# A change to a kernel

A Trainium2 kernel in raw Bass. Each change is traced through the code before it is run; then its result is given, and at the end why.

## The inputs

From the reference program:

~~~python
kernel_name = 'mk_adaln_ffn_d2_seqx_r4_7b3b1c'
~~~

The reference program's inputs, by name, type and shape:

~~~text
x: float32 [2, 1024, 256]
cond_64: float32 [2, 64]
mask_BxS_bf1: bool [2, 1024]
L0_cond_wt: float32 [8, 256]
L0_cond_wg: float32 [8, 64]
L0_cond_w_gate: float32 [8, 256, 128]
L0_cond_w_up: float32 [8, 256, 128]
L0_cond_w_down: float32 [8, 128, 256]
L0_cond_sw_gate: float32 [256, 256]
L0_cond_sw_up: float32 [256, 256]
L0_cond_sw_down: float32 [256, 256]
L0_ffn_router_w: float32 [8, 256]
L0_ffn_expert_gate: float32 [8, 256, 512]
L0_ffn_expert_up: float32 [8, 256, 512]
L0_ffn_expert_down: float32 [8, 512, 256]
L0_ffn_shared_gate: float32 [256, 512]
L0_ffn_shared_up: float32 [256, 512]
L0_ffn_shared_down: float32 [512, 256]
L1_cond_g_norm: float32 [256]
L1_cond_Wq: float32 [256, 1024]
L1_cond_Wkv: float32 [256, 128]
L1_cond_q_scale: float32 [64]
L1_cond_k_scale: float32 [64]
L1_cond_null_attn_bias: float32 [16]
L1_cond_w0: float32 [1, 256]
L1_cond_b0: float32 [256]
L1_cond_g0: float32 [256]
L1_cond_w1: float32 [256, 256]
L1_cond_b1: float32 [256]
L1_cond_g1: float32 [256]
L1_cond_w2: float32 [256, 16]
L1_cond_b2: float32 [16]
L1_cond_Wout: float32 [1024, 256]
L1_cond_g_out: float32 [256]
L1_ffn_Wr: float32 [256, 8]
L1_ffn_W1: float32 [8, 256, 1024]
L1_ffn_W2: float32 [8, 1024, 256]
~~~

## The kernel

This version passes the check below. Parts that the changes do not touch are left out, as marked.

~~~python
import numpy as np
import concourse.bass as bass
from concourse import mybir
from contextlib import ExitStack
F32 = mybir.dt.float32
BF16 = mybir.dt.bfloat16
I32 = mybir.dt.int32
U8 = mybir.dt.uint8
U32 = mybir.dt.uint32
ALU = mybir.AluOpType
ACT = mybir.ActivationFunctionType
AX = mybir.AxisListType.X
P = 128
BATCH, SEQ, D = 2, 1024, 256
TOK = BATCH * SEQ
KT = D // P
NT = TOK // P
BLK = 512
NB = TOK // BLK
TPB = BLK // P
E = 8
HEADS, DH = 16, 64
NCH = HEADS * DH // P
NQ = SEQ // P
HG = 4
NHG = HEADS // HG
UNITS = NQ * NHG
CAP = 640
BITS = 30
NEG = -1.0e30
LROW = P - 1 + SEQ
# ... lines 32 to 38 stand in the diff
SB = 256
MOE = [dict(mt=1, sh=2, pair=True, top=2), dict(mt=4, sh=4, pair=True, top=1),
       dict(mt=8, sh=0, pair=False, top=2)]
NBLK = [TOK * m["top"] // SB + E - 1 for m in MOE[:2]]
# ... lines 43 to 52 left out
def steps_of(l):
    blocks = NBLK[l] if l < 2 else E * len(ETILES)
    return NB * MOE[l]["sh"] + blocks * MOE[l]["mt"]
def build(nc, A):
    ctx = ExitStack()
    with ctx:
        def sb(name, shape, dt=F32):
            return ctx.enter_context(nc.sbuf_tensor(name, shape, dt))
        def sem(name):
            return ctx.enter_context(nc.semaphore(name))
# ... lines 63 to 65 left out
        wbuf = [sb(f"wbuf{i}", [P, 4096]) for i in range(2)]
        wsh = sb("wsh", [P, 3072])
        small = sb("small", [P, 2048])
        TA = sb("TA", [P, HEADS * SEQ])
        PB = sb("PB", [P, 8192])
# ... lines 71 to 73 left out
        vcur = sb("vcur", [P, NQ * (DH + 1)])
# ... lines 75 to 84 left out
        ps = ctx.enter_context(nc.psum_tensor("ps", [P, 8 * BLK], F32))
        def bank(i, n=BLK):
            return ps[:, i * BLK:i * BLK + n]
        ident = cst[:, C_ID:C_ID + P]
        meanm = cst[:, C_MEAN:C_MEAN + P]
        b64 = cst[:, C_B64:C_B64 + P]
        sel2 = cst[:, C_SEL:C_SEL + 2]
        wdesc = cst[:, C_WD:C_WD + E]
        eps = cst[:, C_EPS:C_EPS + 1]
        def pr(name, k=None):
            a, b = PAR[name]
            return par[:, a:b] if k is None else par[:, a + k:a + k + 1]
        def sm(at, n):
            return small[:, at:at + n]
# ... lines 99 to 106 left out
        nblk, eblk = sm(824, 8), sm(832, 8)
        ebase = sm(840, 8)
        thr, cand = sm(896, 8), sm(904, 8)
        cnt, take = sm(912, 8), sm(920, 8)
        cmpb = sb("cmpb", [P, P], BF16)
        stdc, rstd = sm(928, 4), sm(932, 4)
# ... lines 113 to 126 stand in the diff
        xb = [TA[:, 12288 + i * 768:12288 + (i + 1) * 768].rearrange("p (k t) -> p k t", k=KT) for i in range(2)]
        rin = [TA[:, 13824 + i * 768:13824 + (i + 1) * 768].rearrange("p (t d) -> p t d", t=3) for i in range(2)]
        got = [[TA[:, 15360 + (i * 2 + c) * D:15360 + (i * 2 + c + 1) * D] for c in range(2)] for i in range(2)]
        gs = [PB[:, i * BLK:(i + 1) * BLK] for i in range(2)]
        hb = [PB[:, 1024 + i * BLK:1024 + (i + 1) * BLK] for i in range(2)]
        yrow = [PB[:, 2048 + i * 768:2048 + (i + 1) * 768].rearrange("p (t d) -> p t d", t=3) for i in range(2)]
# ... lines 133 to 137 left out
        lsrc = PB[:, 2048:3072].rearrange("p (k t) -> p k t", k=KT)
        lout = PB[:, 3072:4096].rearrange("p (k t) -> p k t", k=KT)
        lrev = lsrc
        posr = PB[:, 4096:5120]
# ... lines 142 to 161 stand in the diff
        d_d = nc.dram_tensor("attn_den", (HEADS, TOK), F32, kind="Internal").ap()
# ... lines 163 to 168 stand in the diff
        wsh_in = sem("wsh_in")
        ln_src, ln_mean, ln_xc, ln_sq = sem("ln_src"), sem("ln_mean"), sem("ln_xc"), sem("ln_sq")
        ln_var, ln_std, ln_rstd, ln_bc, ln_out = (sem("ln_var"), sem("ln_std"), sem("ln_rstd"), sem("ln_bc"),
                                                  sem("ln_out"))
        silu_done, w1_done, w2_done, rows_done, rows_out = (sem("silu_done"), sem("w1_done"), sem("w2_done"),
                                                            sem("rows_done"), sem("rows_out"))
        logits_done, top_diff, top_exp = sem("logits_done"), sem("top_diff"), sem("top_exp")
        ge_ready, ge_count = sem("ge_ready"), sem("ge_count")
        tie_ready, tie_count = sem("tie_ready"), sem("tie_count")
        rank_ready, rank_count = sem("rank_ready"), sem("rank_count")
# ... lines 179 to 188 stand in the diff
        qkv_w_in, wout_in = sem("qkv_w_in"), sem("wout_in")
        q_mm, q_copied, q_sq, q_n2, q_std, q_rn, q_rb, q_norm = (
            sem("q_mm"), sem("q_copied"), sem("q_sq"), sem("q_n2"), sem("q_std"), sem("q_rn"), sem("q_rb"),
            sem("q_norm"))
        q_out = [sem("q_out0"), sem("q_out1")]
        v_mm, v_done, lrev_done = sem("v_mm"), sem("v_done"), sem("lrev_done")
        nk_sq, nk_mm, nk_std, nk_done = sem("nk_sq"), sem("nk_mm"), sem("nk_std"), sem("nk_done")
        toep_in = sem("toep_in")
        kv_cur = sem("kv_cur")
# ... lines 198 to 208 stand in the diff
        y_out = sem("y_out")
        LN_REL, LN_QKV, LN_PROJ = 0, 4, 8
        class Blocks:
            def __init__(self, l):
# ... lines 213 to 225 left out
        def groups(qt):
            n = qt + 1
            return [(a, min(a + 4, n)) for a in range(0, n, 4)]
        EV, _e = [], 0
        for qt in range(NQ):
            EV.append(_e)
            _e += NHG * 2 * len(groups(qt))
        EV_B = _e
        TR_B = 2 * EV_B
        def tr_index(u, h, g):
# ... lines 236 to 241 stand in the diff
            qt, hg = divmod(u, NHG)
            n = len(groups(qt))
            return EV[qt] + hg * 2 * n + (h * n + g) // 2
        @block.sync
        def _(sp):
            for dst, src in ((cst[:, :], A["cst"]), (par[:, :], A["par"]), (xT[:, :, :], A["xT"]),
                             (wrt, A["wrt"]), (wg[0:64, :], A["wg"]), (cond[0:64, :], A["condT"]),
                             (mask8[:, :], A["mask"]), (bits[:, :], A["bits"])):
                sp.dma_start(dst, src).then_inc(const_in, 16)
            sp.dma_start(rows, A["xrows"]).then_inc(rows_in, 16)
            for dst, src in ((posr, A["posr"]), (w1sb, A["w1"]), (w2sb, A["w2"])):
                sp.dma_start(dst, src).then_inc(relw_in, 16)
            sp.wait_ge(pool_init, 3)
            for l in range(3):
                n = SLOTS[l] // P
                sp.dma_start(xs_d[l][0:SLOTS[l], :].rearrange("(p n) d -> p n d", n=n),
                             zrow.unsqueeze(1).broadcast_to((P, n, D))).then_inc(zeroed, 16)
            def shared_weights(l):
                sp.dma_start(wsh[:, 0:wcols(MOE[l]["sh"], True)], A[f"wsh{l}"]).then_inc(wsh_in, 16)
            def blocks(l):
# ... lines 262 to 276 left out
                def store(it, k, n):
                    b = bl.blocks[k]
                    sp.wait_ge(m["yrow"], n + 1)
# ... lines 280 to 288 left out
                sp.wait_ge(m["put"], 16 * NT * MOE[l]["top"])
# ... lines 290 to 296 left out
                def step(it, k, n):
                    sp.wait_ge(m["bt"], n - 1)
                    load(it, k)
                    if bl.blocks[k]["fresh"]:
                        sp.wait_ge(m["down"], (n - (1 if l < 2 else 2)) * mt + ss)
# ... lines 302 to 313 left out
                else:
                    for k in (2, 3):
                        sp.wait_ge(m["bt"], k - 1)
# ... lines 317 to 326 left out
            sp.dma_start(l_d, lrow).then_inc(rows_out, 16)
            shared_weights(1)
            blocks(1)
# ... lines 330 to 337 stand in the diff
                    sp.wait_ge(q_norm, n + 1)
                    sp.dma_start(q_d[:, c, b * BLK:(b + 1) * BLK], qout[c % 2]).then_inc(q_out[c % 2], 16)
# ... lines 340 to 348 stand in the diff
                    sp.dma_start(qtile[qt % 2][:, :, :], q_d[:, :, bass.ds(b * SEQ + qt * P, P)])\
                      .then_inc(q_in[qt % 2], 16)
                sp.wait_ge(kv_cur, b + 1)
                load_q(0)
                load_q(1)
                for u in range(UNITS):
                    qt, hg = divmod(u, NHG)
                    if hg == 0 and 1 <= qt < NQ - 1:
                        sp.wait_ge(sim_done, (b * UNITS + qt * NHG) * HG)
                        load_q(qt + 1)
                    sp.wait_ge(o_copied, b * UNITS + u + 1)
                    sp.dma_start(o_d[:, hg * 2:hg * 2 + 2, bass.ds(b * SEQ + qt * P, P)], obuf[u % 2][:, :, :])\
                      .then_inc(o_out[u % 2], 16)
                    sp.dma_start(d_d[hg * HG:(hg + 1) * HG, bass.ds(b * SEQ + qt * P, P)],
                                 dbuf[u % 2][DH:DH + 1, :].rearrange("a (h q) -> a h q", h=HG))\
                      .then_inc(o_out[u % 2], 16)
                for i in range(2):
# ... lines 366 to 374 stand in the diff
                    for j in range(2):
                        sp.dma_start(rden[j][par_ * 64:par_ * 64 + 64, :, :],
                                     bass.AP(r_d.tensor, (par_ + 8 * j) * TOK + b * BLK,
                                             [[0, 64], [2 * TOK, 4], [1, BLK]])).then_inc(ab_in[b % 2], 16)
            load_ab(0)
            for b in range(1, NB):
                sp.wait_ge(proj_mm, b)
                load_ab(b)
            sp.wait_ge(proj_mm, NB)
            blocks(2)
            sp.wait_ge(M[2]["acc"], NB)
            sp.dma_start(A["out"], xT[:, :, :]).then_inc(y_out, 16)
            sp.wait_ge(y_out, 16)
        @block.tensor
        def _(pe):
            mm = nc.tensor.matmul
# ... lines 391 to 438 left out
            def shared_pe(l, raw):
                m, sh = M[l], MOE[l]["sh"]
                prev = None
                def down(n, mi, s):
# ... lines 443 to 461 left out
            def blocks_pe(l):
                m, bl, mt, pair = M[l], BL[l], MOE[l]["mt"], MOE[l]["pair"]
                ybank = (4, 5) if l < 2 else (4, 5, 2)
                def turn(it, n0, s0, nblk):
# ... lines 466 to 473 left out
                    def down(k, mi, s):
# ... lines 475 to 547 left out
            pe.wait_ge(M[1]["acc"], NB)
            pe.wait_ge(qkv_w_in, 48)
            for b in range(NB):
# ... lines 551 to 558 left out
                for c in range(9):
                    n = b * 9 + c
                    if n >= 2:
                        pe.wait_ge(q_copied, n - 1)
# ... lines 563 to 583 left out
                pe.wait_ge(q_rnT, b + 1)
                for c in range(9):
                    n = b * 9 + c
                    if n >= 2:
# ... lines 588 to 596 stand in the diff
                    if hg == 0:
                        pe.wait_ge(q_in[qt % 2], (b * (NQ // 2) + qt // 2 + 1) * 16)
                    for c in range(2):
                        last = mm(bank(7)[:, 2 * c:2 * c + 2], qtile[qt % 2][:, hg * 2 + c, :], knull,
                                  start=True, stop=True)
                    last.then_inc(null_mm, 1)
# ... lines 603 to 608 stand in the diff
                            last = mm(ps[:, (h % 2) * 2 * BLK + f:(h % 2) * 2 * BLK + f + w],
                                      qtile[qt % 2][base:base + 64, hg * 2 + h // 2, :], kcur[base:base + 64, SEQ - nk + f:SEQ - nk + f + w],
                                      start=True, stop=True)
                        last.then_inc(sim_done, 1)
                pe.wait_ge(kv_cur, b + 1)
                sims(0)
                for u in range(UNITS):
                    qt, hg = divmod(u, NHG)
                    n = 0
                    done = []
# ... lines 619 to 629 stand in the diff
                            n += 1
                    if u + 1 < UNITS:
                        sims(u + 1)
                    for e in range(2):
                        pe.wait_ge(evac[e], b * EV_B + EV[qt] + (hg + 1) * 2 * len(groups(qt)))
# ... lines 635 to 651 stand in the diff
            logits_pe(2, aT)
            rows_pe(2, aT)
            with pe.Fori(0, BITS) as i:
                pe.wait_ge(ge_ready, i + 1)
                mm(bank(7)[:, 0:P], ones_bf[:, :], cmpb[:, :], start=True, stop=True).then_inc(ge_count, 1)
# ... lines 657 to 664 left out
        def _(act):
            fn = nc.scalar.activation
            def ln_act(i):
                act.wait_ge(ln_xc, i + 1)
                fn(sq, xc, ACT.Square).then_inc(ln_sq, 1)
                act.wait_ge(ln_var, i + 1)
                fn(stdc, bank(1)[:, 0:TPB], ACT.Sqrt, bias=eps).then_inc(ln_std, 1)
            def rows_act(l):
# ... lines 673 to 675 left out
                for t in range(NT):
                    act.wait_ge(m["rowt"], t // 2 + 1)
# ... lines 678 to 682 left out
                    ins.then_inc(m["rows"], 1)
            def moe_act(l):
                m, bl, mt, sh, pair = M[l], BL[l], MOE[l]["mt"], MOE[l]["sh"], MOE[l]["pair"]
                f = (ACT.Copy, ACT.Silu, ACT.Relu)[l]
                def steps(s0, sizes):
                    for s, n in enumerate(sizes):
                        act.wait_ge(m["gu"], s0 + s + 1)
                        if pair:
                            if s >= 2:
                                act.wait_ge(m["h"], s0 + s - 1)
                            fn(gs[s % 2][:, 0:n], bank(s % 2, n), f).then_inc(m["act"], 1)
                        else:
                            if s >= 2:
                                act.wait_ge(m["down"], s0 + s - 1)
                            fn(hb[s % 2][:, 0:n], bank(s % 2, n), f).then_inc(m["h"], 1)
# ... lines 698 to 705 left out
            for b in range(2):
                for i in range(2):
                    ln_act(LN_REL + 2 * b + i)
                    act.wait_ge(ln_out, LN_REL + 2 * b + i + 1)
                    fn(lout, lout, ACT.Silu).then_inc(silu_done, 1)
            act.wait_ge(nk_mm, 1)
            fn(kn2, bank(6)[:, 0:1], ACT.Sqrt).then_inc(nk_std, 1)
            def top_act(l):
                act.wait_ge(top_diff, l + 1)
                if l == 0:
                    fn(W2c, Zc, ACT.Exp).then_inc(top_exp, 1)
                elif l == 1:
                    fn(W2c, Zc, ACT.Exp, scale=-1.0).then_inc(top_exp, 1)
                else:
                    fn(R4, R4, ACT.Exp).then_inc(top_exp, 1)
# ... lines 721 to 725 left out
            for b in range(NB):
                ln_act(LN_QKV + b)
                for c in range(9):
                    n = b * 9 + c
# ... lines 730 to 736 stand in the diff
                act.wait_ge(q_n2, b + 1)
                fn(n2s, bank(5)[:, 0:72], ACT.Sqrt).then_inc(q_std, 1)
                act.wait_ge(q_tr, b + 1)
                fn(rnT, bank(5)[0:18, :], ACT.Copy).then_inc(q_rnT, 1)
            with act.Fori(0, BATCH) as b:
                ub = b * UNITS
                def exps(u):
                    qt, hg = divmod(u, NHG)
                    for h in range(HG):
                        act.wait_ge(added, (ub + u) * HG + h + 1)
# ... lines 747 to 755 stand in the diff
                    for h in range(HG):
                        for g, (k0, k1) in enumerate(groups(qt)):
# ... lines 758 to 768 stand in the diff
                    last = fn(lsrc[:, k, :], bank(3 + k), ACT.Copy)
                last.then_inc(ln_src, 1)
                ln_act(LN_PROJ + b)
# ... lines 772 to 775 left out
        def _(pool):
# ... lines 777 to 780 left out
            def put_rows(l):
                m = M[l]
                pool.wait_ge(m["slots"], 1)
# ... lines 784 to 786 left out
                for t in range(NT):
                    if l:
                        pool.wait_ge(m["rows"], t + 1)
                    for c in range(MOE[l]["top"]):
                        nc.gpsimd.indirect_dma_start(
                            out=xs_d[l][:, :], out_offset=bass.IndirectOffsetOnAxis(ap=put_i[:, c * NT + t:c * NT + t + 1], axis=0),
                            in_=rows[:, t, :], in_offset=None).then_inc(m["put"], 16)
            def get_rows(l):
                m, n = M[l], BL[l].total
                pool.wait_ge(m["out0"], 16 * ((n + 1) // 2 + 1))
                pool.wait_ge(m["out1"], 16 * (n // 2 + 1))
                for t in range(NT):
                    if t >= 2:
                        pool.wait_ge(m["mixt"], t - 1)
# ... lines 801 to 807 left out
                get_rows(l)
            for b in range(NB):
                pool.wait_ge(ln_out, LN_QKV + b + 1)
# ... lines 811 to 825 stand in the diff
        def _(dve):
            v = nc.vector
            chain = [0]
            def link(ins):
                chain[0] += 1
                ins.then_inc(dchain, 1)
                dve.wait_ge(dchain, chain[0])
            def ln_dve(i, src, dst, g):
# ... lines 834 to 837 left out
                v.reciprocal(rstd, stdc).then_inc(ln_rstd, 1)
# ... lines 839 to 845 left out
            for b in range(2):
# ... lines 847 to 849 left out
                    last = v.tensor_scalar(lsrc[:, k, :], posr[:, b * BLK:(b + 1) * BLK], pr("w0", k), pr("b0", k),
                                           ALU.mult, ALU.add)
# ... lines 852 to 859 left out
                v.tensor_scalar(lrow[:, P - 1 + b * BLK:P - 1 + (b + 1) * BLK], bank(5)[0:HEADS, :], par[0:HEADS, PAR["b2"][0]:PAR["b2"][1]],
                                None, ALU.add).then_inc(rows_done, 1)
            v.memset(lrow[:, 0:P - 1], NEG).then_inc(rows_done, 1)
            v.tensor_tensor(kn1, pr("nk"), pr("nk"), ALU.mult).then_inc(nk_sq, 1)
            link(v.tensor_scalar(qs8, pr("qs"), 8.0, None, ALU.mult))
            link(v.tensor_copy(maskf, mask8[:, :]))
            dve.wait_ge(nk_std, 1)
            link(v.tensor_scalar(kn2, kn2, 1e-12, None, ALU.max))
            link(v.reciprocal(kn2, kn2))
# ... lines 869 to 876 stand in the diff
            def bt(x):
                return x.unsqueeze(2).broadcast_to((P, NT, E))
            def be(x):
                return x.unsqueeze(1).broadcast_to((P, NT, E))
# ... lines 881 to 888 left out
            def route(l):
# ... lines 890 to 903 left out
                elif l == 1:
# ... lines 905 to 907 left out
                    v.reciprocal(g1, W1c).then_inc(score_done, 1)
                    slots(l)
                else:
                    v.tensor_tensor(t3(R4), L3, bt(M1), ALU.subtract).then_inc(top_diff, 1)
# ... lines 912 to 960 left out
            def slots(l):
# ... lines 962 to 1004 left out
                v.tensor_copy(put_i[:, 0:n], slotf[:, 0:n]).then_inc(M[l]["slots"], 1)
            def shared_dve(l, acc):
                m, sh = M[l], MOE[l]["sh"]
                def add(n):
# ... lines 1009 to 1012 left out
                        v.tensor_copy(a, y).then_inc(m["yacc"], 1)
                    else:
                        v.tensor_tensor(a, a, y, ALU.add).then_inc(m["yacc"], 1)
# ... lines 1016 to 1070 left out
            def mix_dve(l, acc):
                m, top = M[l], MOE[l]["top"]
                def add(b):
                    dve.wait_ge(m["mixt"], (b + 1) * TPB)
                    a = acc[:, :, b * BLK:(b + 1) * BLK]
                    v.tensor_tensor(a, a, ps[:, 2 * (b % 2) * BLK:(2 * (b % 2) + 2) * BLK]
                                    .rearrange("p (k t) -> p k t", k=KT), ALU.add).then_inc(m["acc"], 1)
                for t in range(NT):
                    g = got[t % 2]
                    dve.wait_ge(m[f"get{t % 2}"], 16 * top * (t // 2 + 1))
                    if top == 1:
                        dve.sem_inc(m["mixed"], 1)
                    else:
                        link(v.tensor_scalar(g[0], g[0], wts[:, t:t + 1], None, ALU.mult))
                        v.scalar_tensor_tensor(out=g[0], in0=g[1], scalar=wts[:, NT + t:NT + t + 1], in1=g[0],
                                               op0=ALU.mult, op1=ALU.add).then_inc(m["mixed"], 1)
# ... lines 1087 to 1089 left out
                dve.wait_ge(m["acc"], NB)
# ... lines 1091 to 1098 left out
            for b in range(NB):
# ... lines 1100 to 1105 left out
                v.reciprocal(rns, n2s).then_inc(q_rn, 1)
# ... lines 1107 to 1113 left out
                for c in range(9):
                    n = b * 9 + c
                    dve.wait_ge(q_rb, n + 1)
                    if c < NCH:
                        dst = qout[c % 2]
                        w = b * (NCH // 2) + c // 2
                        if w:
# ... lines 1121 to 1127 stand in the diff
            with dve.Fori(0, BATCH) as b:
                ub = b * UNITS
                at_c = [0]
                def tick(ins):
                    at_c[0] += 1
                    ins.then_inc(att_chain, 1)
                def adds(u):
# ... lines 1135 to 1140 stand in the diff
                    for h in range(HG):
                        off = (hg * HG + h) * SEQ
                        tick(v.tensor_tensor_reduce(out=prob[h][:, 0:nk], in0=ps[:, (h % 2) * 2 * BLK:(h % 2) * 2 * BLK + nk],
                                                    in1=TA[:, off:off + nk], scale=1.0, scalar=-3.0e38,
                                                    op0=ALU.add, op1=ALU.max, accum_out=mx[:, o4 + h:o4 + h + 1]))
                        dve.wait_ge(att_chain, b * ATT_LINKS + at_c[0])
                        if h + 1 < HG:
                            dve.wait_ge(sim_done, (ub + u) * HG + h + 2)
                        v.tensor_scalar(negm[:, o4 + h:o4 + h + 1], mx[:, o4 + h:o4 + h + 1], sn[:, h:h + 1], -1.0,
                                        ALU.max, ALU.mult).then_inc(added, 1)
                    dve.wait_ge(added, (ub + u + 1) * HG)
                    if u:
                        dve.wait_ge(pn_done, ub + u)
                    v.tensor_tensor(dn, sn, negm[:, o4:o4 + 4], ALU.add).then_inc(dn_done, 1)
                v.tensor_copy(kcur[:, :], kall[:, bass.ds(b * SEQ, SEQ)])
                v.tensor_copy(vcur[:, :], vall[:, bass.ds(b * (NQ * (DH + 1)), NQ * (DH + 1))]).then_inc(kv_cur, 1)
                adds(0)
                for u in range(UNITS):
                    qt, hg = divmod(u, NHG)
                    for h in range(HG):
                        for g, (k0, k1) in enumerate(groups(qt)):
# ... lines 1162 to 1169 stand in the diff
                    dve.wait_ge(av_done, ub + u + 1)
                    if u >= 2:
                        dve.wait_ge(o_out[u % 2], b * (UNITS * 16) + (u // 2) * 32)
                    elif u == 0:
                        dve.wait_ge(batch_stored, b + 1)
                    src = bank(6).rearrange("p (c a q) -> p c a q", c=2, a=2)
                    for a in range(2):
# ... lines 1177 to 1184 stand in the diff
                    a = ablk[b % 2][:, 4 * j:4 * j + 4, :]
                    last = v.tensor_tensor(a, a, rden[j], ALU.mult)
                last.then_inc(ab_scaled, 1)
                ln_dve(LN_PROJ + b, lsrc, aT[:, :, b * BLK:(b + 1) * BLK], "go")
# ... lines 1189 to 1191 left out
_OUT = ("out_dram", (P, KT, TOK))
def kernel(**inp):
# ... lines 1194 to 1209 left out
    def rep(a):
        return _np.broadcast_to(a.reshape(1, -1), (P, a.size))
    def dup(a):
        return _np.concatenate([a, a]).reshape(P, 1)
# ... lines 1214 to 1230 left out
    b2 = _np.zeros((P, 1), _np.float32)
    b2[:HEADS, 0] = g["L1_cond_b2"]
    cond = g["cond_64"]
# ... lines 1234 to 1240 stand in the diff
    arr["xrows"] = c(g["x"].reshape(NT, P, D).transpose(1, 0, 2))
    arr["wg"] = c(g["L0_cond_wg"].T)
    arr["condT"] = c(cond.T)
    arr["mask"] = c(g["mask_BxS_bf1"][:, ::-1].reshape(NT, P).T).view(_np.uint8)
    arr["bits"] = c(_np.broadcast_to((1 << _np.arange(BITS - 1, -1, -1)).astype(_np.int32), (P, BITS)))
# ... lines 1246 to 1263 left out
    A = {n: nc.dram_tensor(f"{n}_dram", a.shape, _mybir.dt.from_np(a.dtype), kind="ExternalInput").ap()
         for n, a in arr.items()}
    A["out"] = nc.dram_tensor(_OUT[0], _OUT[1], _mybir.dt.float32, kind="ExternalOutput").ap()
# ... lines 1267 to 1270 left out
~~~

## The check

Each version is built for the chip and then run in the instruction-level simulator with its race detector on. The run must end, and the outputs must be finite and agree with the reference within bounds. A version can fail by a data race, a semaphore race, a deadlock, NaN or inf, wrong values, a read of memory that it has not written, or a refusal by the build. The simulator fills memory that was never written with NaN and refuses most reads of bytes that still belong to an earlier tile.

## Change 1, to the kernel above

~~~diff
--- before.py
+++ after.py
@@ -32,7 +32,7 @@
 PAR = {}
 _at = 0
 for _n, _w in (("w0", 2), ("b0", 2), ("g0", 2), ("b1", 2), ("g1", 2), ("gn", 2), ("go", 2), ("qs", 1),
-               ("ks", 1), ("nk", 1), ("nab", 16), ("nv", 64), ("b2", 1)):
+               ("ks", 1), ("nk", 1), ("nab", 16), ("nv", 1), ("b2", 1)):
     PAR[_n] = (_at, _at + _w)
     _at += _w
 PAR_END = _at
@@ -113,14 +113,15 @@
         qs8, knull, kn1, kn2 = sm(936, 1), sm(937, 2), sm(939, 1), sm(940, 1)
         n2s, rns = sm(944, 72), sm(1016, 72)
         maskf = sm(1088, 16)
-        mx, sn, negm, dn, pn = sm(1104, 8), sm(1112, 4), sm(1120, 8), sm(1128, 4), sm(1136, 8)
+        mx, sn2, negm, dn = sm(1104, 8), sm(1112, 8), sm(1120, 8), sm(1128, 4)
         tabf = sm(1290, 32)
         jcmp = sm(1328, 64)
         kcmp = sm(1400, NTAB * E)
         wrt = sm(1152, 3 * KT * E)
         wg = sm(1200, 8)
         cond = sm(1208, 2)
-        vnull = sm(1216, DH + 1)
+        vsel = sm(1216, 2 * HEADS)
+        pnull = sb("pnull", [P, BATCH * NQ * HEADS])
         yT = TA[:, 0:KT * TOK].rearrange("p (k t) -> p k t", k=KT)
         aT = TA[:, KT * TOK:2 * KT * TOK].rearrange("p (k t) -> p k t", k=KT)
         rows = TA[:, 8192:12288].rearrange("p (t d) -> p t d", t=NT)
@@ -142,20 +143,21 @@
         w1sb = PB[:, 5120:5632]
         w2sb = PB[:, 5632:5664]
         lrow = PB[0:HEADS, 5664:5664 + LROW]
-        qraw = TA[:, 0:9 * BLK].rearrange("p (c t) -> p c t", c=9)
-        qsq = [TA[:, 9 * BLK + i * BLK:9 * BLK + (i + 1) * BLK] for i in range(2)]
-        qout = [TA[:, 11 * BLK + i * BLK:11 * BLK + (i + 1) * BLK] for i in range(2)]
+        qraw = [(wbuf[0][:, c * BLK:(c + 1) * BLK] if c < 8 else wbuf[1][:, 0:BLK]) for c in range(9)]
+        qsq = [wbuf[1][:, (1 + i) * BLK:(2 + i) * BLK] for i in range(2)]
+        qout = [wbuf[1][:, (3 + i) * BLK:(4 + i) * BLK] for i in range(2)]
         wqk = PB[:, 4096:4096 + KT * 9 * P].rearrange("p (k m) -> p k m", k=KT)
         wv = PB[:, 6400:6400 + KT * DH].rearrange("p (k m) -> p k m", k=KT)
         bsel = PB[0:18, 6528:6528 + 9 * P]
         rnT = PB[0:18, 7680:7680 + BLK]
         prob = [PB[:, h * SEQ:(h + 1) * SEQ] for h in range(HG)]
         probT = PB[:, 4096:8192].rearrange("p (k h q) -> p k h q", k=NQ, h=HG)
-        diag = wsh[:, 0:HG * P]
         wout = wbuf[0][:, 0:NCH * D].rearrange("p (c m) -> p c m", c=NCH)
         rden = [wbuf[1][:, 0:2048].rearrange("p (c t) -> p c t", c=4), wbuf[1][:, 2048:4096].rearrange("p (c t) -> p c t", c=4)]
-        dcmp = wsh[:, 1024:1024 + 256]
-        rcmp = wsh[:, 1280:1280 + 256]
+        dcmp, rcmp, pcmp = wsh[:, 0:256], wsh[:, 256:512], wsh[:, 512:768]
+        pnT = wsh[:, 768:1024]
+        wnull = wsh[0:HEADS, 1024:1024 + D]
+        prT = TA[0:HEADS, 0:TOK]
         l_d = nc.dram_tensor("bias_rows", (HEADS, LROW), F32, kind="Internal").ap()
         q_d = nc.dram_tensor("q_tiles", (P, NCH, TOK), F32, kind="Internal").ap()
         o_d = nc.dram_tensor("attn_num", (P, NCH, TOK), F32, kind="Internal").ap()
@@ -163,6 +165,8 @@
         xs_d = [nc.dram_tensor(f"slots_in{l}", (SLOTS[l] + (2 * TOK if l == 2 else 0), D), F32, kind="Internal").ap()
                 for l in range(3)]
         ys_d = [nc.dram_tensor(f"slots_out{l}", (SLOTS[l], D), F32, kind="Internal").ap() for l in range(3)]
+        p_d = nc.dram_tensor("null_prob", (HEADS, TOK), F32, kind="Internal").ap()
+        pr_d = nc.dram_tensor("null_share", (HEADS, TOK), F32, kind="Internal").ap()
         r_d = nc.dram_tensor("attn_rden", (HEADS, TOK), F32, kind="Internal").ap()
         const_in = sem("const_in")
         relw_in = sem("relw_in")
@@ -179,10 +183,11 @@
         score_done, rows_in, zeroed = sem("score_done"), sem("rows_in"), sem("zeroed")
         M = []
         for l in range(3):
-            M.append({n: sem(f"m{l}_{n}") for n in (
-                "rowt", "rows", "slots", "put", "gu", "act", "h", "down", "yacc", "leaky",
-                "w0", "w1", "in0", "in1", "bt", "xb", "yrow", "out0", "out1",
-                "get0", "get1", "mixed", "mixt", "acc")})
+            names = ["slots", "put", "gu", "h", "down", "w0", "w1", "in0", "in1", "bt", "xb", "yrow", "out0", "out1",
+                     "get0", "get1", "mixed", "mixt", "acc"]
+            names += ["rowt", "rows"] if l else ["leaky"]
+            names += ["act", "yacc"] if l < 2 else []
+            M.append({n: sem(f"m{l}_{n}") for n in names})
         dchain, cap_chain, att_chain = sem("dve_chain"), sem("cap_chain"), sem("att_chain")
         q_sqfree, q_tr, q_rnT = sem("q_sqfree"), sem("q_tr"), sem("q_rnT")
         pool_init = sem("pool_init")
@@ -198,11 +203,12 @@
         q_in = [sem("q_in0"), sem("q_in1")]
         null_mm, sim_done, added, dn_done = (sem("null_mm"), sem("sim_done"),
                                                         sem("added"), sem("dn_done"))
-        exp_done, pn_done, diag_done, tr_done = (sem("exp_done"), sem("pn_done"), sem("diag_done"),
-                                                 sem("tr_done"))
+        exp_done, pn_done, tr_done = sem("exp_done"), sem("pn_done"), sem("tr_done")
         evac = [sem("evac_act"), sem("evac_dve")]
         av_done, o_copied = sem("av_done"), sem("o_copied")
         o_out, batch_stored = [sem("o_out0"), sem("o_out1")], sem("batch_stored")
+        pn_tr, pn_cp, pn_out, wn_mm, wn_cp, pr_in = (sem("pn_tr"), sem("pn_cp"), sem("pn_out"), sem("wn_mm"), sem("wn_cp"),
+                                                 sem("pr_in"))
         den_in, rden_done, rden_out = sem("den_in"), sem("rden_done"), sem("rden_out")
         ab_in = [sem("ab_in0"), sem("ab_in1")]
         ab_scaled, proj_mm, proj_cp = sem("ab_scaled"), sem("proj_mm"), sem("proj_cp")
@@ -236,6 +242,9 @@
             qt, hg = divmod(u, NHG)
             n = len(groups(qt))
             return 2 * EV[qt] + (hg * HG + h) * n + g
+        TB = (4, 5, 2, 3, 0, 1)
+        def tr_bank(u, h, g):
+            return TB[(h * len(groups(u // NHG)) + g) % len(TB)]
         def ev_engine(u, h, g):
             return (h * len(groups(u // NHG)) + g) % 2
         def ev_index(u, h, g):
@@ -330,8 +339,10 @@
             sp.wait_ge(rows_out, 16)
             for dst, src in ((wqk[:, :, :], A["wqk"]), (wv[:, :, :], A["wv"]), (bsel, A["bsel"])):
                 sp.dma_start(dst, src).then_inc(qkv_w_in, 16)
-            sp.wait_ge(M[1]["down"], steps_of(1))
-            sp.dma_start(wout, A["wout"]).then_inc(wout_in, 16)
+            sp.wait_ge(M[1]["acc"], NB)
+            for h in range(HEADS):
+                sp.dma_start(TA[:, h * SEQ:(h + 1) * SEQ],
+                             bass.AP(l_d.tensor, h * LROW, [[1, P], [1, SEQ]])).then_inc(toep_in, 16)
             for b in range(NB):
                 for c in range(NCH):
                     n = b * 9 + c
@@ -340,9 +351,7 @@
             for i in range(2):
                 sp.wait_ge(q_out[i], 16 * NB * NCH // 2)
             sp.wait_ge(q_norm, NB * 9)
-            for h in range(HEADS):
-                sp.dma_start(TA[:, h * SEQ:(h + 1) * SEQ],
-                             bass.AP(l_d.tensor, h * LROW, [[1, P], [1, SEQ]])).then_inc(toep_in, 16)
+            sp.dma_start(wout, A["wout"]).then_inc(wout_in, 16)
             sp.sem_inc(batch_stored, 1)
             with sp.Fori(0, BATCH) as b:
                 def load_q(qt):
@@ -366,9 +375,18 @@
                     sp.wait_ge(o_out[i], (b + 1) * (UNITS * 16))
                 sp.sem_inc(batch_stored, 1)
             sp.dma_start(dcmp, d_d.rearrange("h (a t) -> (h a) t", a=8)).then_inc(den_in, 16)
+            sp.wait_ge(pn_cp, 1)
+            for b in range(BATCH):
+                for qt in range(NQ):
+                    sp.dma_start(p_d[:, b * SEQ + qt * P:b * SEQ + (qt + 1) * P],
+                                 pnT[qt * HEADS:(qt + 1) * HEADS, b * P:(b + 1) * P]).then_inc(pn_out, 16)
+            sp.wait_ge(pn_out, 16 * BATCH * NQ)
+            sp.dma_start(pcmp, p_d.rearrange("h (a t) -> (h a) t", a=8)).then_inc(den_in, 16)
             sp.wait_ge(rden_done, 1)
             sp.dma_start(r_d.rearrange("h (a t) -> (h a) t", a=8), rcmp).then_inc(rden_out, 16)
-            sp.wait_ge(rden_out, 16)
+            sp.dma_start(pr_d.rearrange("h (a t) -> (h a) t", a=8), pcmp).then_inc(rden_out, 16)
+            sp.wait_ge(rden_out, 32)
+            sp.dma_start(prT, pr_d).then_inc(pr_in, 16)
             def load_ab(b):
                 sp.dma_start(ablk[b % 2][:, :, :], o_d[:, :, b * BLK:(b + 1) * BLK]).then_inc(ab_in[b % 2], 16)
                 for par_ in range(2):
@@ -588,9 +606,17 @@
                         pe.wait_ge(q_norm, n - 1)
                     mm(bank(6 + n % 2), bsel[:, c * P:(c + 1) * P], rnT, start=True, stop=True).then_inc(q_rb, 1)
                 pe.wait_ge(v_done, b + 1)
-            pe.wait_ge(nk_done, 1)
+            pe.wait_ge(nk_done, 2)
             with pe.Fori(0, BATCH) as b:
                 ub = b * UNITS
+                def left(u, banks):
+                    last = {}
+                    for h in range(HG):
+                        for g in range(len(groups(u // NHG))):
+                            if tr_bank(u, h, g) in banks:
+                                last[ev_engine(u, h, g)] = ev_index(u, h, g) + 1
+                    for e in sorted(last):
+                        pe.wait_ge(evac[e], b * EV_B + last[e])
                 def sims(u):
                     qt, hg = divmod(u, NHG)
                     nk = (qt + 1) * P
@@ -603,6 +629,8 @@
                     for h in range(HG):
                         if u * HG + h >= 2:
                             pe.wait_ge(added, (ub + u) * HG + h - 1)
+                        if h < 2 and u:
+                            left(u - 1, (2 * h, 2 * h + 1))
                         base = (h % 2) * 64
                         for f in range(0, nk, BLK):
                             w = min(BLK, nk - f)
@@ -619,11 +647,13 @@
                     for h in range(HG):
                         pe.wait_ge(exp_done, (ub + u) * HG + h + 1)
                         for g, (k0, k1) in enumerate(groups(qt)):
-                            if n >= 2:
-                                ph, pg = done[n - 2]
+                            if n >= len(TB):
+                                ph, pg = done[n - len(TB)]
                                 pe.wait_ge(evac[ev_engine(u, ph, pg)], b * EV_B + ev_index(u, ph, pg) + 1)
+                            if n == 2:
+                                pe.wait_ge(added, (ub + u + 1) * HG)
                             for kt in range(k0, k1):
-                                o = bank(4 + n % 2)[:, (kt - k0) * P:(kt - k0 + 1) * P]
+                                o = bank(tr_bank(u, h, g))[:, (kt - k0) * P:(kt - k0 + 1) * P]
                                 last = nc.tensor.transpose(o, prob[h][:, kt * P:(kt + 1) * P], ident)
                             last.then_inc(tr_done, 1)
                             done.append((h, g))
@@ -635,17 +665,28 @@
                     if u >= 1:
                         pe.wait_ge(o_copied, ub + u)
                     for kt in range(qt + 1):
-                        mm(bank(6)[0:DH + 1, :], vcur[:, (NQ - 1 - qt + kt) * (DH + 1):(NQ - qt + kt) * (DH + 1)],
-                           probT[:, kt, :, :].rearrange("p h q -> p (h q)"), start=(kt == 0), stop=False)
-                    pe.wait_ge(diag_done, ub + u + 1)
-                    mm(bank(6)[0:DH + 1, :], vnull, diag, start=False, stop=True).then_inc(av_done, 1)
+                        last = mm(bank(6)[0:DH + 1, :], vcur[:, (NQ - 1 - qt + kt) * (DH + 1):(NQ - qt + kt) * (DH + 1)],
+                           probT[:, kt, :, :].rearrange("p h q -> p (h q)"), start=(kt == 0), stop=(kt == qt))
+                    last.then_inc(av_done, 1)
+            pe.wait_ge(pn_done, BATCH * UNITS)
+            for b in range(BATCH):
+                last = nc.tensor.transpose(bank(0)[:, b * P:(b + 1) * P], pnull[:, b * P:(b + 1) * P], ident)
+            last.then_inc(pn_tr, 1)
             pe.wait_ge(wout_in, 16)
+            for c in range(NCH):
+                last = mm(bank(1)[0:HEADS, 0:D], vsel[:, HEADS - 2 - 2 * c:2 * HEADS - 2 - 2 * c], wout[:, c, :],
+                          start=(c == 0), stop=(c == NCH - 1))
+            last.then_inc(wn_mm, 1)
+            pe.wait_ge(pn_cp, 1)
+            pe.wait_ge(wn_cp, 1)
+            pe.wait_ge(pr_in, 16)
             for b in range(NB):
                 pe.wait_ge(ab_scaled, b + 1)
                 for k in range(KT):
+                    mm(bank(3 + k), wnull[:, k * P:(k + 1) * P], prT[:, b * BLK:(b + 1) * BLK], start=True, stop=False)
                     for c in range(NCH):
                         last = mm(bank(3 + k), wout[:, c, k * P:(k + 1) * P], ablk[b % 2][:, c, :],
-                                  start=(c == 0), stop=(c == NCH - 1))
+                                  start=False, stop=(c == NCH - 1))
                 last.then_inc(proj_mm, 1)
                 ln_pe(LN_PROJ + b, lsrc)
             pe.wait_ge(ln_out, LN_PROJ + NB)
@@ -730,7 +771,7 @@
                     act.wait_ge(q_mm, n + 1)
                     if b >= 1:
                         act.wait_ge(q_norm, n - 9 + 1)
-                    fn(qraw[:, c, :], bank(3 + c % 2), ACT.Copy).then_inc(q_copied, 1)
+                    fn(qraw[c], bank(3 + c % 2), ACT.Copy).then_inc(q_copied, 1)
                     if c >= 2:
                         act.wait_ge(q_sqfree, b * 8 + c - 1)
                     fn(qsq[c % 2], bank(3 + c % 2), ACT.Square).then_inc(q_sq, 1)
@@ -747,9 +788,7 @@
                         fn(prob[h][:, 0:(qt + 1) * P], prob[h][:, 0:(qt + 1) * P], ACT.Exp,
                            bias=negm[:, (u % 2) * 4 + h:(u % 2) * 4 + h + 1]).then_inc(exp_done, 1)
                     act.wait_ge(dn_done, ub + u + 1)
-                    if u >= 2:
-                        act.wait_ge(diag_done, ub + u - 1)
-                    fn(pn[:, (u % 2) * 4:(u % 2) * 4 + 4], dn, ACT.Exp).then_inc(pn_done, 1)
+                    fn(pnull[:, bass.ds(b * (NQ * HEADS) + (qt * HEADS + hg * HG), HG)], dn, ACT.Exp).then_inc(pn_done, 1)
                 exps(0)
                 for u in range(UNITS):
                     qt, hg = divmod(u, NHG)
@@ -758,11 +797,14 @@
                             if ev_engine(u, h, g) != 0:
                                 continue
                             act.wait_ge(tr_done, b * TR_B + tr_index(u, h, g) + 1)
-                            n = (h * len(groups(qt)) + g) % 2
-                            fn(probT[:, k0:k1, h, :], bank(4 + n)[:, 0:(k1 - k0) * P]
+                            fn(probT[:, k0:k1, h, :], bank(tr_bank(u, h, g))[:, 0:(k1 - k0) * P]
                                .rearrange("p (k q) -> p k q", q=P), ACT.Copy).then_inc(evac[0], 1)
                     if u + 1 < UNITS:
                         exps(u + 1)
+            act.wait_ge(pn_tr, 1)
+            fn(pnT, bank(0)[:, 0:BATCH * P], ACT.Copy).then_inc(pn_cp, 1)
+            act.wait_ge(wn_mm, 1)
+            fn(wnull, bank(1)[0:HEADS, 0:D], ACT.Copy).then_inc(wn_cp, 1)
             for b in range(NB):
                 act.wait_ge(proj_mm, b + 1)
                 for k in range(KT):
@@ -811,15 +853,6 @@
                 if b:
                     pool.wait_ge(v_mm, b)
                 nc.gpsimd.tensor_copy(lrev, lout[:, :, ::-1]).then_inc(lrev_done, 1)
-            with pool.Fori(0, BATCH) as b:
-                for u in range(UNITS):
-                    pool.wait_ge(pn_done, b * UNITS + u + 1)
-                    pool.wait_ge(av_done, b * UNITS + u) if u else None
-                    nc.gpsimd.tensor_tensor(
-                        diag.rearrange("p (h q) -> p h q", h=HG),
-                        ident.unsqueeze(1).broadcast_to((P, HG, P)),
-                        pn[:, (u % 2) * 4:(u % 2) * 4 + 4].unsqueeze(2).broadcast_to((P, HG, P)),
-                        ALU.mult).then_inc(diag_done, 1)
             put_rows(2)
             get_rows(2)
         @block.vector
@@ -869,8 +902,8 @@
             link(v.tensor_tensor(kn2, kn2, pr("nk"), ALU.mult))
             link(v.tensor_tensor(kn2, kn2, pr("ks"), ALU.mult))
             v.tensor_scalar(knull, sel2, kn2, None, ALU.mult).then_inc(nk_done, 1)
-            link(v.tensor_copy(vnull[:, 0:DH], pr("nv")))
-            v.memset(vnull[:, DH:DH + 1], 1.0).then_inc(nk_done, 1)
+            link(v.memset(vsel, 0.0))
+            v.tensor_scalar(vsel[:, HEADS - 2:HEADS], sel2, pr("nv"), None, ALU.mult).then_inc(nk_done, 1)
             L3 = L.rearrange("p (t e) -> p t e", e=E)
             def t3(x):
                 return x.rearrange("p (t e) -> p t e", e=E)
@@ -1121,7 +1154,7 @@
                             dve.wait_ge(q_out[c % 2], 16 * w)
                     else:
                         dst = kall[:, (b ^ 1) * BLK:((b ^ 1) + 1) * BLK]
-                    v.scalar_tensor_tensor(out=dst, in0=qraw[:, c, :], scalar=(qs8 if c < NCH else pr("ks")),
+                    v.scalar_tensor_tensor(out=dst, in0=qraw[c], scalar=(qs8 if c < NCH else pr("ks")),
                                            in1=bank(6 + n % 2), op0=ALU.mult, op1=ALU.mult).then_inc(q_norm, 1)
             dve.wait_ge(v_done, NB)
             dve.wait_ge(q_norm, NB * 9)
@@ -1135,6 +1168,7 @@
                     qt, hg = divmod(u, NHG)
                     nk = (qt + 1) * P
                     o4 = (u % 2) * 4
+                    sn = sn2[:, o4:o4 + 4]
                     dve.wait_ge(null_mm, ub + u + 1)
                     dve.wait_ge(sim_done, (ub + u) * HG + 1)
                     tick(v.tensor_tensor(sn, bank(7)[:, 0:HG], pr("nab")[:, hg * HG:(hg + 1) * HG], ALU.add))
@@ -1162,8 +1196,7 @@
                             if ev_engine(u, h, g) != 1:
                                 continue
                             dve.wait_ge(tr_done, b * TR_B + tr_index(u, h, g) + 1)
-                            n = (h * len(groups(qt)) + g) % 2
-                            v.tensor_copy(probT[:, k0:k1, h, :], bank(4 + n)[:, 0:(k1 - k0) * P]
+                            v.tensor_copy(probT[:, k0:k1, h, :], bank(tr_bank(u, h, g))[:, 0:(k1 - k0) * P]
                                           .rearrange("p (k q) -> p k q", q=P)).then_inc(evac[1], 1)
                     if u + 1 < UNITS:
                         adds(u + 1)
@@ -1177,8 +1210,10 @@
                         v.tensor_copy(obuf[u % 2][a * 64:a * 64 + 64, :, :], src[0:DH, :, a, :])
                     v.tensor_copy(dbuf[u % 2][DH:DH + 1, :], bank(6)[DH:DH + 1, :]).then_inc(o_copied, 1)
                 assert at_c[0] == ATT_LINKS
-            dve.wait_ge(den_in, 16)
-            v.reciprocal(rcmp, dcmp).then_inc(rden_done, 1)
+            dve.wait_ge(den_in, 32)
+            link(v.tensor_tensor(dcmp, dcmp, pcmp, ALU.add))
+            link(v.reciprocal(rcmp, dcmp))
+            v.tensor_tensor(pcmp, pcmp, rcmp, ALU.mult).then_inc(rden_done, 1)
             for b in range(NB):
                 dve.wait_ge(ab_in[b % 2], 16 * 5 * (b // 2 + 1))
                 for j in range(2):
@@ -1234,7 +1269,7 @@
     pieces = dict(w0=col(g["L1_cond_w0"][0]), b0=col(g["L1_cond_b0"]), g0=col(g["L1_cond_g0"]),
                   b1=col(g["L1_cond_b1"]), g1=col(g["L1_cond_g1"]), gn=col(g["L1_cond_g_norm"]),
                   go=col(g["L1_cond_g_out"]), qs=dup(g["L1_cond_q_scale"]), ks=dup(g["L1_cond_k_scale"]),
-                  nk=dup(cond[0]), nab=rep(g["L1_cond_null_attn_bias"]), nv=rep(cond[1]), b2=b2)
+                  nk=dup(cond[0]), nab=rep(g["L1_cond_null_attn_bias"]), nv=dup(cond[1]), b2=b2)
     arr["par"] = c(_np.concatenate([pieces[n] for n in PAR], axis=1))
     arr["wrt"] = c(_np.concatenate([flat(feat(g["L0_cond_wt"].T)), flat(feat(g["L0_ffn_router_w"].T)),
                                     flat(feat(g["L1_ffn_Wr"]))], axis=1))
~~~

### Trace

**Step 1. Hunks in order.**
- `PAR`: `nv` narrows from 64 columns to 1.
- `small`: `sn` becomes `sn2` (1112..1119), `pn` goes, and `vnull` becomes `vsel` (1216..1247). New tensor `pnull` is [128, 256].
- `qraw`, `qsq` and `qout` move from `TA` to `wbuf`; `diag` goes; `pcmp`, `pnT` and `wnull` join `wsh`; `prT` is put on `TA`.
- New DRAM tensors `p_d` and `pr_d`. Per-layer semaphore names are trimmed, `diag_done` goes, six semaphores are added.
- `tr_bank` rotates transposes over banks 4,5,2,3,0,1.
- SP: Toeplitz loads come earlier and `wout` later; null probabilities make a DRAM round trip.
- PE: `left`, an `added` wait at `n == 2`, no null term in AV, and `pnull` transposes, `wnull` matmuls and a seed matmul in the projection.
- ACT, Pool and DVE follow; the host uses `nv=dup(cond[1])`.

**Step 2. Transpose banks within a unit.** Sims of even h write banks 0,1 and of odd h banks 2,3. For qt=0 there is one group per head, so n=0..3 takes banks 4,5,2,3. For qt=7 there are two, so n=0..7 takes 4,5,2,3,0,1,4,5. Could n=2 overwrite scores that DVE has yet to read? `if n == 2: pe.wait_ge(added, (ub + u + 1) * HG)` requires all four heads of u to be read, and later n follow on the same queue. That wait needs only sims of u, issued one unit earlier, and DVE runs `adds(u)` before it evacuates u, so no cycle forms. At n=6, `done[0]` is awaited on engine 0, and bank 4 comes back only then. Since 6 is even, both users of a bank share one evacuating engine.

**Step 3. Sims of u+1 against evacuations of u.** `sims(u + 1)` is issued before the full `evac` wait. With h=0 it calls `left(u, (0, 1))`. At qt=7, n=4 (engine 0) and n=5 (engine 1) hold banks 0 and 1. `ev_index` gives EV[7]+hg*4+2 for both, and the wait is that plus 1, which is exactly those evacuations. With h=1, banks 2,3 are n=2,3 and the index term is 1, plus 1. For qt=3, h=0 finds no bank 0,1 entry and h=1 finds n=2,3. The evacuations depend only on `tr_done` already issued. Heads 2,3 come later on the PE queue, behind `added`.
At u=0 of b=1 `left` is skipped; the closing loop over `evac` for u=31 covered every bank. Then `adds(u+1)` on DVE reads bank 0 only after `sim_done`, after ACT left it, so two readers do not meet in a bank.

**Step 4. Waits lost with `diag`.** `pn` had two halves guarded by `diag_done`. Now ACT writes `pnull[:, b*128 + qt*16 + hg*4 ..+4]`: first trip columns 0..3, b=0 u=31 columns 124..127, last trip 252..255. Each column is written once, so no guard is required. `dn` is still guarded by DVE's `pn_done` wait. In AV, `stop=(kt == qt)` and `last.then_inc(av_done, 1)` keep one increment per unit; qt=0 has start and stop on one matmul. Pool's loop held no increments besides `diag_done`, and `put_rows(2)` still waits on `slots` and `rows`.

**Step 5. `sn2` and `vsel`.** `sn2` ends at 1120, where `negm` begins. `vsel` lies inside old `vnull`. The memset is linked on `dchain` before the scaled `sel2` lands in columns 14,15, closing the same-engine overlap. `nk_done` totals 2, as PE now awaits.

**Step 6. QKV in `wbuf`.** c=0..7 fills wbuf[0] to 4096; wbuf[1] holds c=8 at 0..511, `qsq` to 1535, `qout` to 2559. Might layer 1 weights still be in use? ACT writes after `q_mm`, issued by PE after `pe.wait_ge(M[1]["acc"], NB)` and all its layer 1 matmuls. `wout` enters wbuf[0] after `q_norm` reaches 36, so every `qraw` read is over; `rden` enters wbuf[1] after both `q_out` waits.

**Step 7. Toeplitz rows loaded early.** They cover all of `TA`. The chain `get` → `mixed` → `mixt` → `acc` ends the uses of `rows`, `rin`, `xb` and `got`. Does QKV still read `TA`? The earlier version put `qraw`, `qsq` and `qout` over columns 0..6655 during QKV, so the LN source for b=1 could not lie there; `lout` and `lrev` are in `PB`. The views of `xc` and `sq` are in left-out lines. `l_d` is complete by `sp.wait_ge(rows_out, 16)`.

**Step 8. Null path.** PE awaits `pn_done` 64 and transposes two 128-column blocks to bank 0, already evacuated. Partition qt*16+head, column b*128+q: `pnT[qt*HEADS:(qt+1)*HEADS, b*P:(b+1)*P]` goes to the matching tokens of `p_d`. Sixteen DMAs give 256, which is awaited before `pcmp` is loaded. `den_in` 32 is the full sum of both loads. DVE adds, reciprocates and multiplies with links, and `rden_done` comes on the last, so `rcmp` and `pcmp` are both stored after completion. `rden_out` 32 precedes the `prT` load, `pr_in` the matmul. The Trainium skill's DMA page says that only the full completion count shows that data landed; each wait here takes the full count.
`prT` overwrites Toeplitz columns 0..2047 after `rden_done`, hence after all DVE reads; `aT` starts at 4096.

**Step 9. `wnull` arithmetic.** c=0 uses `vsel[:, 14:30]`, so columns 14,15 map to rows 0,1; c=7 uses 0:16 and rows 14,15. Head = 2c+a matches `obuf` with chunk hg*2+c and half a. The result is the null value passed through `wout`, scaled by p/(d+p): the former sum, split. Bank 1 is free and copied out by ACT; `pn_cp` and `wn_cp` precede the `ln_pe` reuse. Banks 3 and 4 each get one start, on the K=16 seed, then additions. The Trainium skill's PSUM page lets matmuls without the first flag add where the bit is set, and the seed sets all 512 columns on all 128 partitions.

**Step 10. Cycle and build checks.** PE awaits `pr_in`; SP needs `pn_cp` (ACT after `pn_tr`, already issued) and `rden_done` (DVE, dependent on `den_in`). None needs the projection. `wout_in` was issued before attention. Semaphores: layers take 22+23+21=66 instead of 72, one goes, six come, net one fewer. `act` and `yacc` of layer 2 occur in the printed code only under `pair` or shared experts; `rows` of layer 0 is behind `if l:`. Uses in left-out lines cannot be checked. SBUF grows by 1024 minus 252 bytes if `par` has width `PAR_END`; the total cannot be formed.

**Step 11. Weighing.** No printed line yields a fault. The riskiest new access is the sims of u+1 writing banks that still hold transposes of u, closed by `left(u - 1, (2 * h, 2 * h + 1))` with `added` at `n == 2`. The residual risk is in unseen `TA` or `wsh` views and trimmed names. The forecast is a pass.

Verdict before the run: it passes the check (chance of passing: 85 in 100).

### Result

The version passed the check.

## Why change 1 passed

A near version failed with a data race:

~~~text
PsumBankConflict: PSUM bank conflict (core 0): PE WRITE(ps) and the earlier DVE READ(ps) both use PSUM bank 2, partitions 0-31, and nothing orders them: the earlier instruction is DVE instruction #511 and engine PE is only synchronized with DVE instructions through #510.
[cut]
~~~

From that version to this one (the hunks that bear on the fault; 17 others are left out):

~~~diff
--- before.py
+++ after.py
@@ -636,4 +651,6 @@
                                 ph, pg = done[n - len(TB)]
                                 pe.wait_ge(evac[ev_engine(u, ph, pg)], b * EV_B + ev_index(u, ph, pg) + 1)
+                            if n == 2:
+                                pe.wait_ge(added, (ub + u + 1) * HG)
                             for kt in range(k0, k1):
                                 o = bank(tr_bank(u, h, g))[:, (kt - k0) * P:(kt - k0 + 1) * P]
~~~

The place most easily broken is the widened transpose rotation. `TB = (4, 5, 2, 3, 0, 1)` sends the third transpose group (n=2) into bank 2, and odd heads' scores lie in banks 2 and 3. With qt below 4 there is one group per head, so n=2 is head 2; `exp_done` for head 2 implies only that its `negm` was written. DVE's `tensor_tensor_reduce` for head 3 comes next and still reads bank 2.

That fits the near version's message: PE is synchronized through DVE #510 and the read is #511. Likely #510 is head 2's `negm` and #511 head 3's reduction; the message does not name them. With qt of 4 or more, n=2 is head 1, and head 3's reduction would lie three instructions past the last ordered one.

This version adds `if n == 2: pe.wait_ge(added, (ub + u + 1) * HG)`, so all four heads are read before any transpose of the unit enters a score bank; later groups follow in PE order. For the next unit's scores, `left(u - 1, (2 * h, 2 * h + 1))` guards the opposite direction.

The rule is the message's and the Trainium skill's PSUM page: two engines on one bank and quadrant must be ordered.

The trace in hindsight. The forecast was right. Step 2 decided it: it asked whether n=2 could overwrite unread scores and closed that with the `added` wait, the line whose absence fits the near version's conflict. Step 3 closed the return direction through `left`, and its index terms recount correctly. The counts of 64 units, 256 for `pn_out`, 36 for `q_norm` and 66 against 72 semaphores also recount. Step 7 inferred the safety of the early Toeplitz loads partly from the old `TA` layout, with the views of `xc` and `sq` unseen; step 10 left the trimmed names and the SBUF total open. The pass settles these for the simulator. A chip run: not run.

To carry over. When transpose outputs are rotated into PSUM banks that also hold scores, find the first group to reach each such bank and check that its wait covers the last head read from that bank, not only the head being transposed. Check the next unit's score writes against the evacuations too.
